# A change to a kernel

A Trainium2 kernel in raw Bass. Each change is traced through the code before it is run; then its result is given, and at the end why.

## The inputs

From the reference program:

~~~python
kernel_name = 'mk_flamingo_gated_d1_seqx_r4_1186a5'
~~~

The reference program's inputs, by name, type and shape:

~~~text
x: float32 [32, 256, 256]
ctx_2048: float32 [32, 77, 512]
g_xattn: float32 [1]
g_ffn: float32 [1]
L0_xattn_Wq: float32 [256, 1024]
L0_xattn_Wkv: float32 [512, 2048]
L0_xattn_null_kv: float32 [2, 64]
L0_xattn_Wout: float32 [1024, 256]
L0_xattn_ln_scale: float32 [256]
L0_xattn_ln_bias: float32 [256]
L0_ffn_Wr: float32 [256, 32]
L0_ffn_br: float32 [32]
L0_ffn_Wg_s: float32 [256, 128]
L0_ffn_bg_s: float32 [128]
L0_ffn_Wu_s: float32 [256, 128]
L0_ffn_bu_s: float32 [128]
L0_ffn_Wd_s: float32 [128, 256]
L0_ffn_bd_s: float32 [256]
L0_ffn_Wg: float32 [32, 256, 128]
L0_ffn_bg: float32 [32, 128]
L0_ffn_Wu: float32 [32, 256, 128]
L0_ffn_bu: float32 [32, 128]
L0_ffn_Wd: float32 [32, 128, 256]
L0_ffn_bd: float32 [32, 256]
~~~

## The kernel

This version passes the check below. Parts that the changes do not touch are left out, as marked.

~~~python
from contextlib import ExitStack
import concourse.bass as bass
from concourse import mybir
F32 = mybir.dt.float32
F32R = mybir.dt.float32r
I32 = mybir.dt.int32
U32 = mybir.dt.uint32
ACT = mybir.ActivationFunctionType
ALU = mybir.AluOpType
AX = mybir.AxisListType
P = 128
B, N, D = 32, 256, 256
M, CTX = 77, 512
J = M + 1
HEADS, DH = 16, 64
INNER = HEADS * DH
PAIRS = HEADS // 2
HP = PAIRS // 2
TT = N // P
DC, CC = D // P, CTX // P
T = B * N
SCALE = DH ** -0.5
LN_EPS, OUT_EPS = 1e-5, 1e-6
ROUTED, TOPK = 32, 8
I = 128
EW = 2 * DC * I + D
PACKED = EW + 2
LOWEST = -3.0e38
PAGE = 512
PQ = PAGE // P
PAGES = T * TOPK // PAGE + ROUTED
ROW = D + ROUTED
FILL = 4
FIRST_FILLS = (ROUTED + FILL + FILL) // FILL
DENSE = T // PAGE
ROUNDS = DENSE + PAGES
DEPTH = 4
XT = 3
STACK = 3 * ROUTED + 2
CG, CBLOCKS = 8, 2
CGROUPS = B // CG
CROWS = CG * M
CBATCHES = CG // CBLOCKS
CCOLS = CROWS // CBLOCKS
CTILES = -(-CROWS // P)
CRING = ["K00", "K01", "C4"] + [f"K0{i}" for i in range(2, PAIRS)] + [f"K1{i}" for i in range(PAIRS)] + [
    "V00", "V01", "V10", "V11", "C0", "V20", "V21", "C1", "V30", "V31", "C2", "V40", "V41", "C3"]
CBANK = 8
PIECE, STAGES = 1024, 4
CTURN = -(-len(CRING) // CBANK) * CBANK
KPART = 2
CSLOTS = 2
RING = ["X", "N2", "Oa", "T0a", "T1a", "T1b", "Ob", "L", "Q0", "Q1", "-0", "PV0a", "PV0b", "R", "T2a", "T3a",
        "Q2", "T3b", "Q3", "-1", "PV1a", "PV1b", "-2", "-3"]
NBANK = 4
EVICTED = [n for n in RING if n[0] not in "OLR-"]
UNITS = 2 * TT
REST = J - DH
BUFFERS = 3
ROUTE = ["biased", "logits", "top", "without_top", "mask", "divisor", "affinity", "picked", "total", "placed", "next_end",
         "total_safe", "opened", "over", "page", "total_inv", "moved", "owner", "page_shift", "over_shift", "cursor", "grown",
         "slot", "scaled_inv", "key", "page_end", "top_key", "weight", "kept"]
def runs(name, b):
    if name[0] == "-":
        return False
    if name in ("N2", "L", "R"):
        return 2 <= b <= B + 1
    if name[0] == "O":
        return 1 <= b <= B
    return 0 <= b < B if name[0] in "TP" else -1 <= b < B - 1
def nth(names, name, b):
    return (b + 1) * len(names) + (names.index(name) + 1)
def split_product(eng, out, left, right, start=True, stop=True):
    eng.matmul(out, left[0], right[0], start=start, stop=False)
    eng.matmul(out, left[1], right[0], start=False, stop=False)
    return eng.matmul(out, left[0], right[1], start=False, stop=stop)
def routed(name, b):
    return (b - 2) * len(ROUTE) + ROUTE.index(name) + 1
def iterations(step):
    for b in range(-2, B + 2):
        step(b, b % 2, b // 2)
def counted(names, semaphore):
    left_out = [0]
    def skip():
        left_out[0] += 1
    def signal(instruction):
        instruction.then_inc(semaphore, 1 + left_out[0])
        left_out[0] = 0
    return skip, signal
def context_phase(nc, ctx, dram, wq, wo, blank):
    def sb(name, shape, dt=F32):
        return ctx.enter_context(nc.sbuf_tensor(name, shape, dt))
    def sem(name):
        return ctx.enter_context(nc.semaphore(name))
    ident = sb("ident0", [P, P])
    wkv = [sb(f"wkv_{s}", [P, CC, 2 * INNER], F32R) for s in "hl"]
    stage = [sb(f"stage{i}", [P, PIECE]) for i in range(STAGES)]
# ... lines 98 to 102 left out
    banks = [ctx.enter_context(nc.psum_tensor(f"bank{i}", [P, 512], F32)) for i in range(CBANK)]
# ... lines 104 to 117 left out
    def staged(i):
        shape = pieces[i][1][0].shape
        s = stage[i % STAGES][:, :]
        return s.rearrange("p (c n) -> p c n", c=shape[1]) if len(shape) == 3 else s
# ... lines 122 to 124 left out
    def size(t):
        return min(P, CROWS - t * P)
    def bank(name):
        return banks[CRING.index(name) % CBANK]
    def made_in(name, g):
        return g < CGROUPS - 1 if name in ("C0", "C1", "C2", "C3") else g >= 0
    def at(names, name, g):
        return (g + 1) * len(names) + names.index(name) + 1
    def key_unit(name, g):
        return PAIRS // KPART * (g * CBLOCKS + int(name[1])) + int(name[2]) // KPART
    halves = [(slice(0, DH), 0), (slice(DH, P), J)]
    def value_unit(name, g):
        return g * CTILES + int(name[1])
    with nc.Block() as block:
        @block.sync
        def _(sp):
            def load_rows(t, g):
                sp.dma_start(rows[0:size(t), t, :], ctx_rows[g * CROWS + t * P:g * CROWS + t * P + size(t), :]).then_inc(rows_loaded[t], 16)
            def load_piece(i):
                if i >= STAGES:
                    sp.wait_ge(w_lo, i - STAGES + 1)
                sp.dma_start(staged(i), pieces[i][0]).then_inc(w_loaded[i % STAGES], 16)
            def fill_pages(first, pages):
                rows = dram["pages"][first * PAGE:(first + pages) * PAGE, :].rearrange("(a p q) f -> p a q f", p=P, q=PQ)
                sp.dma_start(rows, blank[:, :, :].unsqueeze(1).broadcast_to([P, pages, PQ, ROW])).then_inc(filled, 16)
            for t in range(CTILES):
                load_rows(t, 0)
# ... lines 152 to 192 left out
        def _(pool):
            pool.memset(ident[:, :], 0.0).then_inc(made, 1)
            pool.wait_ge(made, 1)
            pool.affine_select(out=ident[:, :], in_=ident[:, :], compare_op=ALU.not_equal, fill=1.0, base=0,
                               pattern=[[-1, P]], channel_multiplier=1).then_inc(made, 1)
            for slot in keys:
                for tile in slot:
                    last = pool.memset(tile[:, :, :, :].rearrange("p b q j -> p (b q j)").bitcast(F32), 0.0)
            last.then_inc(keys_zeroed, 1)
            pool.memset(blank[:, :, :], 0.0).then_inc(blank_made, 1)
        @block.scalar
        def _(act):
            skip, signal = counted(CRING, hi)
            def split_high(i):
                _, dst, factor = pieces[i]
                act.wait_ge(w_loaded[i % STAGES], 16 * (i // STAGES + 1))
                act.activation(dst[0], staged(i), ACT.Copy, scale=factor).then_inc(w_hi, 1)
            def step(g):
                for name in CRING:
# ... lines 212 to 254 left out
            def split_low(i):
                _, dst, factor = pieces[i]
                dve.wait_ge(w_hi, i + 1)
                dve.scalar_tensor_tensor(out=dst[1], in0=staged(i), scalar=factor, in1=dst[0].bitcast(F32),
                                         op0=ALU.mult, op1=ALU.subtract).then_inc(w_lo, 1)
# ... lines 260 to 298 left out
        def _(pe):
            skip, signal = counted(CRING, full)
            def free(name, g):
                i, step = CRING.index(name) - CBANK, g
                while True:
                    if i < 0:
                        i, step = i + CTURN, step - 1
                    if step < -1:
                        return
                    if i < len(CRING) and made_in(CRING[i], step):
                        pe.wait_ge(lo, at(CRING, CRING[i], step))
                        return
                    i -= CBANK
            def step(g):
                for name in CRING:
# ... lines 314 to 318 left out
                    if name[0] == "C":
                        ahead = 0 if name == "C4" else 1
                        pe.wait_ge(rows_loaded[i], 16 * (g + ahead + 1))
                        for c in range(CC):
                            last = pe.transpose(ps[:, c * P:c * P + size(i)], rows[0:size(i), i, c * P:(c + 1) * P],
# ... lines 324 to 345 left out
def weight_views(w):
    return (w[:, 0:DC * I].rearrange("p (c i) -> p c i", c=DC), w[:, DC * I:2 * DC * I].rearrange("p (c i) -> p c i", c=DC),
            w[:, 2 * DC * I:EW])
def attention_phase(nc, ctx, dram, wq, wo, blank, opened_by, rows, kept_index, ahead):
    def sb(name, shape, dt=F32):
        return ctx.enter_context(nc.sbuf_tensor(name, shape, dt))
    def sem(name):
        return ctx.enter_context(nc.semaphore(name))
    ident = sb("ident", [P, P])
# ... lines 355 to 391 left out
    before = sb("before", [P, P], F32R)
# ... lines 393 to 423 left out
    sim = [ctx.enter_context(nc.psum_tensor(f"sim{i}", [P, 2, 512], F32)) for i in range(2)]
    ring = [ctx.enter_context(nc.psum_tensor(f"ring{i}", [P, 512], F32)) for i in range(NBANK)]
    const_loaded, null_loaded, zeroed, made = sem("const_loaded"), sem("null_v_loaded"), sem("zeroed"), sem("made")
    null_hi, null_lo, null_placed = sem("null_v_hi"), sem("null_v_lo"), sem("null_placed")
    gate_ready, rows_ready = sem("gate_ready"), sem("rows_ready")
    x_loaded, res_loaded = sem("x_loaded"), sem("res_loaded")
    keys_loaded = sem("keys_loaded")
    values_loaded = [sem(f"values_loaded_{s}") for s in "hl"]
    x1_stored = [sem(f"x1_stored{i}") for i in range(2)]
    weights_stored, scattered = ([sem(f"{n}{i}") for i in range(BUFFERS)] for n in ("weights_stored", "scattered"))
    x2_stored = sem("x2_stored")
    route_made, routing_set, filled = sem("route_made"), sem("routing_set"), sem("filled2")
    ahead_loaded, shared_gated, shared_hi = sem("ahead_loaded"), sem("shared_gated"), sem("shared_hi")
    shared_row_ready, stack_placed = sem("shared_row_ready"), sem("stack_placed")
    router_hi, router_lo, exp_logits_done = sem("router_hi"), sem("router_lo"), sem("exp_logits_done")
    ring_full, ring_hi, ring_lo = sem("ring_full"), sem("ring_hi"), sem("ring_lo")
    sim_full, max_done, exp_done = sem("sim_full"), sem("max_done"), sem("exp_done")
    inv_done, probs_ready = sem("inv_done"), sem("probs_ready")
    stats_done, aggregated, var_done, eps_done, rstd_done, shift_done, applied = (
        [sem(f"{n}{i}") for i in range(3)] for n in ("stats_done", "aggregated", "var_done", "eps_done", "rstd_done", "shift_done", "applied"))
    biased, scaled, summed = sem("biased"), sem("scaled"), sem("summed")
    x_tiles = dram["x"].rearrange("b (t p) d -> b p t d", p=P)
    x1_tiles = dram["x1"].rearrange("(b t p) d -> b p t d", t=TT, p=P)
    x2_cols = [dram[f"x2T_{s}"].rearrange("c p n -> p c n") for s in "hl"]
    weight_tiles = dram["weights"].rearrange("(b t p) e -> b p t e", t=TT, p=P)
    def main_values(part, pair):
        return v_main[part][:, pair, :]
    def rest_values(part, half, pair):
        return v_rest[part][0:PAIRS * REST, half, pair, :]
    def rest_place(part, head, first, count):
        col = head % 2 * DH
        return v_rest[part][head * REST + first:head * REST + first + count, :, head // 2, col:col + DH].bitcast(F32)
    def buffer(batch):
        return rows[batch % BUFFERS]
    def bank(name):
        return ring[RING.index(name) % NBANK]
    def scores(u):
        return sim[u % 2][:, :, 0:4 * J].rearrange("p a (h j) -> p a h j", j=J)
# ... lines 462 to 476 left out
    with nc.Block() as block:
        @block.sync
        def _(sp):
            def load_keys(batch):
                for part, name in zip(kT, ("keys_h", "keys_l")):
                    sp.dma_start(part[:, :, :].rearrange("p q j -> p (q j)").bitcast(F32), dram[name][batch]).then_inc(keys_loaded, 16)
            def load_values(batch):
                for part, name in enumerate(("values_h", "values_l")):
                    by_head = dram[name][batch * M:(batch + 1) * M, :].rearrange("m (f h d) -> m f h d", f=2, d=DH)
                    by_pair = dram[name][batch * M:(batch + 1) * M, :].rearrange("m (q s d) -> m q s d", s=2, d=DH)
                    for s in range(2):
                        sp.dma_start(v_main[part][s * DH:(s + 1) * DH, :, s * DH:(s + 1) * DH].bitcast(F32),
                                     by_pair[0:DH, :, s, :]).then_inc(values_loaded[part], 16)
                    for head in range(PAIRS):
                        sp.dma_start(rest_place(part, head, 0, REST - 1), by_head[DH:M, :, head, :]).then_inc(values_loaded[part], 16)
# ... lines 492 to 502 left out
            def place_null_values():
                sp.wait_ge(null_lo, 1)
                for part in range(2):
                    for head in range(PAIRS):
                        sp.dma_start(rest_place(part, head, REST - 1, 1),
                                     null_v_split[part][:, :].bitcast(F32).unsqueeze(1).broadcast_to([1, 2, DH])).then_inc(null_placed, 16)
            def load_ahead():
                for dst, name in zip(weight_views(shared), ("Wg_s", "Wu_s", "Wd_s")):
                    src = dram[name] if name == "Wd_s" else dram[name].rearrange("(c p) i -> p c i", p=P)
                    sp.dma_start(dst, src).then_inc(ahead_loaded, 16)
                for i in range(3):
                    sp.dma_start(bias_rows[i * ROUTED:(i + 1) * ROUTED, :], dram["bd"]).then_inc(ahead_loaded, 16)
                sp.dma_start(shared_row[:, :], dram["bd_s"].unsqueeze(0)).then_inc(ahead_loaded, 16)
                with nc.allow_non_contiguous_dma(reason="two columns of 128 elements"):
                    for i, name in enumerate(("bg_s", "bu_s")):
                        sp.dma_start(ahead["shared_bias"][:, i:i + 1], dram[name].unsqueeze(1)).then_inc(ahead_loaded, 16)
            def step(b, par, h):
                if b == B - 2:
# ... lines 521 to 533 left out
                if 0 <= b < PAGES // FILL - FIRST_FILLS:
                    if b > 0:
                        sp.wait_ge(filled, 16 * b)
                    blank_rows = dram["pages"][(FIRST_FILLS + b) * FILL * PAGE:(FIRST_FILLS + b + 1) * FILL * PAGE, :]
                    sp.dma_start(blank_rows.rearrange("(a p q) f -> p a q f", p=P, q=PQ),
                                 blank[:, :, :].unsqueeze(1).broadcast_to([P, FILL, PQ, ROW])).then_inc(filled, 16)
                if 0 <= b <= B - 2:
                    sp.wait_ge(sim_full, UNITS * (b + 1))
# ... lines 542 to 551 left out
                    sp.dma_start(weight_tiles[b - 2], buffer(b - 2)[:, :, D:ROW]).then_inc(weights_stored[(b - 2) % BUFFERS], 16)
            iterations(step)
            sp.wait_ge(x2_stored, 32 * B)
            for i in range(2):
                sp.wait_ge(x1_stored[i], 16 * (B // 2))
            for i in range(BUFFERS):
                sp.wait_ge(weights_stored[i], 16 * len(range(i, B, BUFFERS)))
                sp.wait_ge(scattered[i], 16 * TT * TOPK * len(range(i, B - 2, BUFFERS)))
            sp.wait_ge(shared_row_ready, 1)
            for i, part in enumerate(shared_row_split):
                sp.dma_start(ahead["bias_stack"][3 * ROUTED + i:3 * ROUTED + i + 1, :].bitcast(F32), part[:, :].bitcast(F32)).then_inc(stack_placed, 16)
            sp.wait_ge(stack_placed, 32)
            sp.wait_ge(ahead_loaded, 144)
        @block.gpsimd
        def _(pool):
            pool.memset(ident[:, :], 0.0).then_inc(made, 1)
            pool.wait_ge(made, 1)
            pool.affine_select(out=ident[:, :], in_=ident[:, :], compare_op=ALU.not_equal, fill=1.0, base=0,
                               pattern=[[-1, P]], channel_multiplier=1).then_inc(made, 1)
            pool.memset(minus_half[:, :], -0.5).then_inc(made, 1)
            for i, eps in enumerate((LN_EPS, OUT_EPS, LN_EPS)):
                pool.memset(eps_col[i][:, :], eps).then_inc(made, 1)
            pool.wait_ge(made, 6)
            for t in (*(v[:, :, :].rearrange("p q d -> p (q d)") for v in v_main),
                      *(v[:, :, :, :].rearrange("p f q d -> p (f q d)") for v in v_rest)):
                last = pool.memset(t.bitcast(F32), 0.0)
            last.then_inc(zeroed, 1)
            pool.memset(triangle[:, :], 1.0).then_inc(routing_set, 1)
            pool.wait_ge(routing_set, 1)
            pool.affine_select(out=triangle[:, :], in_=triangle[:, :], compare_op=ALU.is_gt, fill=0.0, base=0,
                               pattern=[[1, P]], channel_multiplier=-1).then_inc(routing_set, 1)
            pool.wait_ge(routing_set, 2)
            pool.tensor_copy(before[:, :], triangle[:, :]).then_inc(routing_set, 1)
            pool.memset(every[:, :].bitcast(F32), 1.0).then_inc(routing_set, 1)
            pool.memset(ones[:, :], 1.0).then_inc(routing_set, 1)
            pool.memset(cursor[:, :], 0.0).then_inc(routing_set, 1)
            pool.memset(page_end[:, :], 0.0).then_inc(routing_set, 1)
            pool.memset(page[1][:, :], -1.0).then_inc(routing_set, 1)
            def make_rstd(i, batch):
                pool.wait_ge(var_done[i], batch + 1)
                pool.tensor_tensor(var_eps[i][:, :], mean_var[i][:, :, 1], eps_col[i][:, :], ALU.add).then_inc(eps_done[i], 1)
                pool.wait_ge(eps_done[i], batch + 1)
                pool.tensor_tensor(rstd[i][:, :], var_eps[i][:, :], minus_half[:, :], ALU.pow).then_inc(rstd_done[i], 1)
                pool.wait_ge(rstd_done[i], batch + 1)
                pool.tensor_tensor(shift[i][:, :], minus_mean[i][:, :], rstd[i][:, :], ALU.mult).then_inc(shift_done[i], 1)
            def scatter(b, picks):
                batch = b - 3
                for k in picks:
                    at = batch * TT * TOPK + k
                    pool.indirect_dma_start(dram["pages"], bass.IndirectOffsetOnAxis(ap=kept_index[:, at:at + 1].bitcast(U32), axis=0),
                                            buffer(batch)[:, k // TOPK, :], None).then_inc(scattered[batch % BUFFERS], 16)
# ... lines 603 to 638 left out
        def _(act):
            skip, signal = counted(EVICTED, ring_hi)
            def place_null():
                act.wait_ge(null_loaded, 16)
                act.activation(null_v_split[0][:, :], null_v[:, :], ACT.Copy).then_inc(null_hi, 1)
            def prepare():
                act.wait_ge(const_loaded, 96)
                act.activation(gate[:, 1:2], gate[:, 0:1], ACT.Tanh).then_inc(gate_ready, 1)
                act.activation(gate2[:, 1:2], gate2[:, 0:1], ACT.Tanh).then_inc(gate_ready, 1)
                act.activation(router_w[:, :, 0, :], router[:, :, :], ACT.Copy).then_inc(router_hi, 1)
            def exp(u, b):
                act.wait_ge(max_done, UNITS * b + u + 1)
                if UNITS * b + u >= 2:
                    act.wait_ge(probs_ready, UNITS * b + u - 1)
                for h in range(PAIRS):
                    last = act.activation(exps[u % 2][:, h, :], scores(u)[:, h // 4, h % 4, :], ACT.Exp,
                                          bias=minus_max[u][:, h:h + 1], accum_out=row_sum[u][:, h:h + 1])
                last.then_inc(exp_done, 1)
            def high(name, b):
                if not runs(name, b):
                    return skip()
                act.wait_ge(ring_full, nth(RING, name, b))
                if name == "N2" and b >= 3:
                    act.wait_ge(x2_stored, 32 * (b - 2))
                src, dst = destination(name)
                signal(act.activation(dst[0], src, ACT.Copy))
            def apply(i, out, src, batch):
                act.wait_ge(shift_done[i], batch + 1)
                for t in range(TT):
                    last = act.activation(out[:, t, :], src(t), ACT.Identity, bias=shift[i][:, t:t + 1], scale=rstd[i][:, t:t + 1])
                last.then_inc(applied[i], 1)
            def step(b, par, h):
                here = 0 <= b <= B - 1
                if b == -1:
                    place_null()
                if b == 0:
                    prepare()
                if b == B + 1:
                    act.wait_ge(shared_gated, 1)
                    act.activation(ahead["shared_split"][0][:, :], shared[:, :], ACT.Copy).then_inc(shared_hi, 1)
                    act.activation(ahead["bias_stack"][0:3 * ROUTED, :], bias_rows[:, :], ACT.Copy).then_inc(shared_hi, 1)
                    act.activation(shared_row_split[0][:, :], shared_row[:, :], ACT.Copy).then_inc(shared_hi, 1)
                if -1 <= b <= B - 2:
                    if b >= 0:
                        act.wait_ge(ring_full, nth(RING, "X", b - 1))
                    apply(0, xn, lambda t: x_in[:, t, :], b + 1)
                if 2 <= b <= B + 1:
                    if b - 2 >= BUFFERS:
                        act.wait_ge(scattered[(b - 2) % BUFFERS], 16 * TT * TOPK * ((b - 2) // BUFFERS))
                    apply(2, buffer(b - 2)[:, :, 0:D], lambda t: x1[par][:, t, :], b - 2)
# ... lines 689 to 709 left out
        def _(dve):
            skip, signal = counted(EVICTED, ring_lo)
            def split_null():
                dve.wait_ge(null_hi, 1)
                dve.tensor_tensor(null_v_split[1][:, :], null_v[:, :], null_v_split[0][:, :].bitcast(F32), ALU.subtract).then_inc(null_lo, 1)
            def prepare():
                dve.wait_ge(gate_ready, 2)
                for row in (scale_row, bias_row):
                    dve.tensor_scalar(row[:, :], row[:, :], gate[:, 1:2], None, ALU.mult).then_inc(rows_ready, 1)
                dve.wait_ge(router_hi, 1)
                dve.tensor_tensor(router_w[:, :, 1, :], router[:, :, :], router_w[:, :, 0, :].bitcast(F32), ALU.subtract).then_inc(router_lo, 1)
            def maximum(u, b):
                dve.wait_ge(sim_full, UNITS * b + u + 1)
                dve.tensor_reduce(minus_max[u][:, :].rearrange("p (a h) -> p a h", a=2), scores(u), AX.X,
                                  ALU.max, negate=True).then_inc(max_done, 1)
# ... lines 725 to 737 left out
            def statistics(i, src, batch):
                if batch:
                    dve.wait_ge(applied[i], batch)
                for t in range(TT):
                    last = dve.bn_stats(stats[i][:, t, :], src(t))
                last.then_inc(stats_done[i], 1)
                dve.wait_ge(stats_done[i], batch + 1)
                for t in range(TT):
                    last = dve.bn_aggr(mean_var[i][:, t, :], stats[i][:, t, :])
                last.then_inc(aggregated[i], 1)
                dve.wait_ge(aggregated[i], batch + 1)
                dve.tensor_scalar(minus_mean[i][:, :], mean_var[i][:, :, 0], -1.0, None, ALU.mult).then_inc(var_done[i], 1)
            def each_tile(row):
                return row[:, :].unsqueeze(1).broadcast_to([P, TT, ROUTED])
            def made_by(step, b):
                dve.wait_ge(route_made, routed(step, b))
# ... lines 754 to 839 left out
            def low(name, b):
                if not runs(name, b):
                    return skip()
                dve.wait_ge(ring_hi, nth(EVICTED, name, b))
                src, dst = destination(name)
                signal(dve.tensor_tensor(dst[1], src, dst[0].bitcast(F32), ALU.subtract))
            def step(b, par, h):
# ... lines 847 to 851 left out
                if b == B + 1:
# ... lines 853 to 860 left out
                    dve.tensor_tensor(ahead["bias_stack"][low_rows, :], bias_rows[low_rows, :],
                                      ahead["bias_stack"][low_rows, :].bitcast(F32), ALU.subtract)
                    dve.tensor_tensor(shared_row_split[1][:, :], shared_row[:, :], shared_row_split[0][:, :].bitcast(F32),
                                      ALU.subtract).then_inc(shared_row_ready, 1)
                if here:
                    maximum(0, b)
# ... lines 867 to 903 left out
        def _(pe):
            skip, signal = counted(RING, ring_full)
            def similarity(u, b):
                n = UNITS * b + u
                pe.wait_ge(ring_lo, nth(EVICTED, "Q3", b - 1))
                pe.wait_ge(keys_loaded, 32 * (b + 1))
                if n >= 2:
                    pe.wait_ge(exp_done, n - 1)
                tt, half = u % 2, u // 2
                for i in range(HP):
                    pair = half * HP + i
                    last = split_product(pe, sim[u % 2][:, i // 2, (i % 2) * 2 * J:(i % 2 + 1) * 2 * J],
                                         [t[:, pair, tt * P:(tt + 1) * P] for t in qT], [t[:, pair, :] for t in kT])
                last.then_inc(sim_full, 1)
            def accumulate(out, products):
                for k, (left, right) in enumerate(products):
                    last = split_product(pe, out, left, right, start=k == 0, stop=k == len(products) - 1)
                return last
# ... lines 922 to 939 left out
            def output(name, b, par):
# ... lines 941 to 1004 left out
                else:
                    pe.wait_ge(applied[2], b - 1)
                    for c in range(DC):
                        for t in range(TT):
                            last = pe.transpose(ps[:, c * N + t * P:c * N + (t + 1) * P], buffer(b - 2)[:, t, c * P:(c + 1) * P], ident[:, :])
                signal(last)
            pe.wait_ge(made, 2)
            def step(b, par, h):
                here = 0 <= b <= B - 1
                if here:
                    similarity(0, b)
                    similarity(1, b)
                for name in RING if b >= -1 else ():
                    output(name, b, par)
                    if name == "Oa" and here:
                        similarity(2, b)
                        similarity(3, b)
            iterations(step)
def expert_phase(nc, ctx, dram, opened_by, rows, kept_index, ahead):
    def sb(name, shape, dt=F32):
        return ctx.enter_context(nc.sbuf_tensor(name, shape, dt))
    def sem(name):
        return ctx.enter_context(nc.semaphore(name))
    ident = sb("ident2", [P, P])
    shared_split, bias_stack, shared_bias = ahead["shared_split"], ahead["bias_stack"], ahead["shared_bias"]
    expert_no = sb("expert_no", [P, ROUTED])
    page_no = sb("page_no", [P, 2])
    hit = sb("hit", [P, B * ROUTED])
    owner_sum = sb("owner_sum", [P, 2])
    owner_wide = sb("owner_wide", [P, 2, P])
    owner_row = sb("owner_row", [1, PAGES], I32)
    owner = sb("owner", [P, PAGES])
    xin = [sb(f"xin{i}", [P, PQ, ROW]) for i in range(DEPTH)]
    weights = [sb(f"weights{i}", [P, PQ, STACK]) for i in range(DEPTH)]
    w_raw = [sb(f"w_raw{i}", [P, PACKED]) for i in range(DEPTH)]
    w_split = [[sb(f"w{i}_{s}", [P, EW], F32R) for s in "hl"] for i in range(DEPTH)]
    xT = [[sb(f"xT{i}_{s}", [P, DC, PAGE], F32R) for s in "hl"] for i in range(XT)]
    weightT = [sb(f"weightT{i}", [STACK, PAGE], F32R) for i in range(DEPTH)]
    act_gate = [sb(f"act_gate{i}", [P, PAGE]) for i in range(2)]
    hidden = [sb(f"hidden{i}", [P, PAGE]) for i in range(2)]
    hid = [[sb(f"hid{i}_{s}", [P, PAGE], F32R) for s in "hl"] for i in range(2)]
    y = [sb(f"y{i}", [P, PQ, D]) for i in range(DEPTH)]
    pick = sb("pick", [P, PQ, ROUTED])
    row_weight = [sb(f"row_weight{i}", [P, PQ]) for i in range(DEPTH)]
    parts = [sb(f"parts{i}", [P, TOPK + 1, D]) for i in range(TT)]
    out_rows = [sb(f"out_rows{i}", [P, D]) for i in range(TT)]
    xps = ctx.enter_context(nc.psum_tensor("xps", [P, DC, PAGE], F32))
    gu = [[ctx.enter_context(nc.psum_tensor(f"{n}{i}", [P, PAGE], F32)) for n in ("gate_ps", "up_ps")] for i in range(2)]
    yps = ctx.enter_context(nc.psum_tensor("yps", [P, PQ, D], F32))
    made, table_set, owner_found, owner_spread, owner_full, owner_ready = (
        sem(n) for n in ("made2", "table_set", "owner_found", "owner_spread", "owner_full", "owner_ready"))
# ... lines 1056 to 1060 left out
    xT_loaded = [sem(f"xT_loaded{i}") for i in range(XT)]
    x_full, x_hi, x_lo, w_hi, w_lo = (sem(n) for n in ("x_full", "x_hi", "x_lo", "w2_hi", "w2_lo"))
    gate_full, up_full, silu_done, hidden_ready, hid_hi, hid_lo, down_full = (
        sem(n) for n in ("gate_full", "up_full", "silu_done", "hidden_ready", "hid_hi", "hid_lo", "down_full"))
# ... lines 1065 to 1071 left out
    x2_cols = [dram[f"x2T_{s}"].rearrange("c p n -> p c n") for s in "hl"]
    x1_tiles = dram["x1"].rearrange("(n q p) d -> n p q d", q=PQ, p=P)
    weight_tiles = dram["weights"].rearrange("(n q p) e -> n p q e", q=PQ, p=P)
    page_rows = dram["pages"].rearrange("(n p q) f -> n p q f", q=PQ, p=P)
    result_rows = dram["results"].rearrange("(n p q) d -> n p q d", q=PQ, p=P)
    dense_tiles = dram["dense"].rearrange("(n q p) d -> n p q d", q=PQ, p=P)
    dense_rows = dram["dense"].rearrange("(b t p) d -> b t p d", t=TT, p=P)
    out_tiles = dram["out"].rearrange("b (t p) d -> b t p d", t=TT, p=P)
    first_turn = DENSE // DEPTH
    turns = ROUNDS // DEPTH
    LAG = first_turn + ROUTED // DEPTH + 2
    left = range(turns - LAG, B)
    def moved_by(turn, s, k):
        return turn + (s + k) // DEPTH, (s + k) % DEPTH
    def exists(turn, s, k):
        if not isinstance(turn, int):
            return True
        return 0 <= DEPTH * turn + s + k < ROUNDS
    def is_dense(turn):
        return isinstance(turn, int) and turn < first_turn
    def is_first_page(turn):
        return isinstance(turn, int) and turn == first_turn
    def number(turn, s):
        return DEPTH * turn + s
    def page_of(turn, s):
        return DEPTH * (turn - first_turn) + s
    def rounds(step):
        for turn in range(turns):
            for s in range(DEPTH):
                step(turn, s, turn - LAG if turn >= LAG else None)
    def is_zero(batch):
        return isinstance(batch, int) and batch == 0
    def x1_rows(s):
        return parts[s // 2][:, PQ * (s % 2):PQ * (s % 2 + 1), :]
    with nc.Block() as block:
        @block.sync
        def _(sp):
            def load_x2(n):
                if n >= XT:
                    sp.wait_ge(up_full, n - XT + 1)
                for cols, part in zip(x2_cols, xT[n % XT]):
                    sp.dma_start(part[:, :, :].bitcast(F32), cols[:, :, n * PAGE:(n + 1) * PAGE]).then_inc(xT_loaded[n % XT], 16)
            def load_weights(n):
                if n >= DEPTH:
                    sp.wait_ge(x_full, DC * (n - DEPTH + 1))
                sp.dma_start(weights[n % DEPTH][:, :, 0:ROUTED], weight_tiles[n]).then_inc(weights_loaded[n % DEPTH], 16)
            def load(turn, s):
                n = number(turn, s)
                j = page_of(turn, s)
                if not is_first_page(turn):
                    sp.wait_ge(row_ready, j - DEPTH + 1)
                    sp.wait_ge(x_full, DC * (n - DEPTH + 1))
                sp.dma_start(xin[s][:, :, :], page_rows[j]).then_inc(rows_loaded[s], 16)
                e = sp.value_load(owner_row[0:1, bass.ds(j, 1)], min_val=0, max_val=ROUTED - 1)
                if not is_first_page(turn):
                    sp.wait_ge(hidden_ready, n - DEPTH + 1)
                sp.dma_start(w_raw[s][:, :], dram["experts"][bass.ds(e, 1), :, :].rearrange("a p f -> p (a f)")).then_inc(w_loaded[s], 16)
            def load_x1(n):
                s = n % DEPTH
                if n >= DEPTH:
                    sp.wait_ge(dve_out, n - DEPTH + 1)
                sp.dma_start(x1_rows(s), x1_tiles[n]).then_inc(x1_loaded[s], 16)
            def store(turn, s):
                n = number(turn, s)
                if is_dense(turn):
                    sp.wait_ge(dve_out, n + 1)
                    sp.dma_start(dense_tiles[n], y[s][:, :, :]).then_inc(stored[s], 16)
                else:
                    sp.wait_ge(act_out, n - DENSE + 1)
                    sp.dma_start(result_rows[page_of(turn, s)], y[s][:, :, :]).then_inc(stored[s], 16)
            def load_dense(batch, t):
                if not is_zero(batch):
                    sp.wait_ge(combined[t], batch)
                sp.dma_start(parts[t][:, TOPK, :], dense_rows[batch, t]).then_inc(dense_loaded[t], 16)
            def store_out(batch, t):
                sp.wait_ge(combined[t], batch + 1)
                sp.dma_start(out_tiles[batch, t], out_rows[t][:, :]).then_inc(out_stored[t], 16)
# ... lines 1149 to 1191 left out
        def _(pool):
            pool.memset(ident[:, :], 0.0).then_inc(made, 1)
            pool.wait_ge(made, 1)
            pool.affine_select(out=ident[:, :], in_=ident[:, :], compare_op=ALU.not_equal, fill=1.0, base=0,
                               pattern=[[-1, P]], channel_multiplier=1).then_inc(made, 1)
            pool.iota(expert_no[:, :], [[1, ROUTED]], base=0, channel_multiplier=0, allow_small_or_imprecise_dtypes=True).then_inc(table_set, 1)
# ... lines 1198 to 1204 left out
            for batch in range(B):
                last_turn = min(batch + LAG - 2, turns - 1)
                done = dram["results"][0:DEPTH * (last_turn - first_turn + 1) * PAGE, :]
                for s in range(DEPTH):
                    pool.wait_ge(stored[s], 16 * (last_turn + 1))
# ... lines 1210 to 1215 left out
                                                bass.IndirectOffsetOnAxis(ap=kept_index[:, at:at + 1].bitcast(U32), axis=0)).then_inc(parts_loaded[t], 16)
        @block.scalar
        def _(act):
            def x_high(turn, s):
                m = number(turn, s)
                if is_dense(turn):
                    act.wait_ge(x_full, DC * (m + 1))
                    if m >= DEPTH:
                        act.wait_ge(down_full, 2 * (m - DEPTH + 1))
                    act.activation(weightT[s][:, :], xps[0:STACK, 0, :], ACT.Copy).then_inc(x_hi, DC)
                    return
                for c in range(DC):
                    act.wait_ge(x_full, DC * m + c + 1)
                    act.activation(xT[m % XT][0][:, c, :], xps[:, c, :], ACT.Copy).then_inc(x_hi, 1)
            def w_high(turn, s):
                act.wait_ge(w_loaded[s], 16 * (turn - first_turn + 1))
                if not is_first_page(turn):
                    act.wait_ge(down_full, 2 * (number(turn, s) - DEPTH + 1))
                act.activation(w_split[s][0][:, :], w_raw[s][:, 0:EW], ACT.Copy).then_inc(w_hi, 1)
            def evict(turn, s):
                m = number(turn, s)
                act.wait_ge(row_ready, m - DENSE + 1)
                act.wait_ge(stored[s], 16 * turn)
                for q in range(PQ):
                    if q % 2 == 0:
                        act.wait_ge(down_full, 2 * m + 1 + q // 2)
                    last = act.activation(y[s][:, q, :], yps[:, q, :], ACT.Copy, scale=row_weight[s][:, q:q + 1])
                last.then_inc(act_out, 1)
            def step(turn, s, batch=None):
# ... lines 1245 to 1259 left out
                if not (isinstance(n, int) and n < 2):
                    act.wait_ge(down_full, 2 * (n - 1))
                act.activation(hid[s % 2][0][:, :], hidden[s % 2][:, :], ACT.Copy).then_inc(hid_hi, 1)
            x_high(0, 0)
            rounds(step)
# ... lines 1265 to 1267 left out
        def _(dve):
            def x_low(turn, s):
                m = number(turn, s)
                if is_dense(turn):
                    dve.wait_ge(x_hi, DC * (m + 1))
                    low_rows = slice(ROUTED, 2 * ROUTED)
                    dve.tensor_tensor(weightT[s][low_rows, :], xps[low_rows, 0, :], weightT[s][low_rows, :].bitcast(F32),
                                      ALU.subtract).then_inc(x_lo, DC)
                    return
                for c in range(DC):
                    dve.wait_ge(x_hi, DC * m + c + 1)
                    dve.tensor_tensor(xT[m % XT][1][:, c, :], xps[:, c, :], xT[m % XT][0][:, c, :].bitcast(F32),
                                      ALU.subtract).then_inc(x_lo, 1)
            def spread(n):
                dve.wait_ge(weights_loaded[n % DEPTH], 16 * (n // DEPTH + 1))
                w = weights[n % DEPTH]
                dve.tensor_copy(w[:, :, ROUTED:3 * ROUTED].rearrange("p q (a e) -> p q a e", a=2),
                                w[:, :, 0:ROUTED].unsqueeze(2).broadcast_to([P, PQ, 2, ROUTED])).then_inc(weights_spread, 1)
            def w_low(turn, s):
                dve.wait_ge(w_hi, page_of(turn, s) + 1)
                dve.tensor_tensor(w_split[s][1][:, :], w_raw[s][:, 0:EW], w_split[s][0][:, :].bitcast(F32), ALU.subtract).then_inc(w_lo, 1)
            def evict(turn, s):
                m = number(turn, s)
                dve.wait_ge(x1_loaded[s], 16 * (turn + 1))
                dve.wait_ge(down_full, 2 * (m + 1))
                if turn > 0:
                    dve.wait_ge(stored[s], 16 * turn)
                for a in range(0, PQ, 2):
                    last = dve.tensor_tensor(y[s][:, a:a + 2, :], yps[:, a:a + 2, :], x1_rows(s)[:, a:a + 2, :], ALU.add)
                last.then_inc(dve_out, 1)
            def weigh(turn, s):
                j = page_of(turn, s)
                dve.wait_ge(rows_loaded[s], 16 * (turn - first_turn + 1))
                dve.scalar_tensor_tensor(out=pick[:, :, :], in0=expert_no[:, :].unsqueeze(1).broadcast_to([P, PQ, ROUTED]),
                                         scalar=owner[:, bass.ds(j, 1)], in1=xin[s][:, :, D:ROW],
                                         op0=ALU.is_equal, op1=ALU.mult).then_inc(picked, 1)
                dve.wait_ge(picked, j + 1)
                dve.tensor_reduce(row_weight[s][:, :], pick[:, :, :], AX.X, ALU.add).then_inc(row_ready, 1)
            def sum_half(batch, t):
                dve.wait_ge(parts_loaded[t], 16 * TOPK * (batch + 1))
                dve.tensor_tensor(parts[t][:, 0:4, :], parts[t][:, 0:4, :], parts[t][:, 4:8, :], ALU.add).then_inc(half_summed[t], 1)
            def sum_rest(batch, t):
                dve.wait_ge(half_summed[t], batch + 1)
                dve.tensor_tensor(parts[t][:, 0:2, :], parts[t][:, 0:2, :], parts[t][:, 2:4, :], ALU.add).then_inc(summed_four[t], 1)
                dve.wait_ge(summed_four[t], batch + 1)
                dve.tensor_tensor(parts[t][:, 0, :], parts[t][:, 0, :], parts[t][:, 1, :], ALU.add).then_inc(summed_eight[t], 1)
                dve.wait_ge(summed_eight[t], batch + 1)
                dve.wait_ge(dense_loaded[t], 16 * (batch + 1))
                if not is_zero(batch):
                    dve.wait_ge(out_stored[t], 16 * batch)
                dve.tensor_tensor(out_rows[t][:, :], parts[t][:, 0, :], parts[t][:, TOPK, :], ALU.add).then_inc(combined[t], 1)
            def combine(batch, s):
                if s >= 2:
                    (sum_half if s == 2 else sum_rest)(batch, 0)
                elif not is_zero(batch):
                    (sum_half if s == 0 else sum_rest)(batch - 1, 1)
            def step(turn, s, batch=None):
# ... lines 1325 to 1333 left out
                if n == 1:
                    dve.wait_ge(owner_full, 1)
                    dve.tensor_copy(owner[:, :], xps[:, 1, 0:PAGES]).then_inc(owner_ready, 1)
                    dve.tensor_copy(owner_row[:, :], xps[0:1, 1, 0:PAGES]).then_inc(owner_ready, 1)
                if n + 2 < DENSE:
                    spread(n + 2)
# ... lines 1340 to 1342 left out
                dve.wait_ge(up_full, n + 1)
                bias = shared_bias[:, 1:2] if is_dense(turn) else w_raw[s][:, EW + 1:EW + 2]
                dve.scalar_tensor_tensor(out=hidden[s % 2][:, :], in0=gu[s % 2][1][:, :], scalar=bias, in1=act_gate[s % 2][:, :],
                                         op0=ALU.add, op1=ALU.mult).then_inc(hidden_ready, 1)
                if exists(turn, s, 2) and not is_dense(moved_by(turn, s, 2)[0]):
                    w_low(*moved_by(turn, s, 2))
                dve.wait_ge(hid_hi, n + 1)
                dve.tensor_tensor(hid[s % 2][1][:, :], hidden[s % 2][:, :], hid[s % 2][0][:, :].bitcast(F32), ALU.subtract).then_inc(hid_lo, 1)
            for w in weights:
                dve.memset(w[:, :, 3 * ROUTED:STACK], 1.0)
            for n in range(2):
                spread(n)
            x_low(0, 0)
            for i in range(2):
                dve.wait_ge(table_set, 2)
                if i:
                    dve.wait_ge(owner_found, 1)
                dve.scalar_tensor_tensor(out=hit[:, :].rearrange("p (b e) -> p b e", b=B),
                                         in0=opened_by[:, :].rearrange("p (b e) -> p b e", b=B), scalar=page_no[:, i:i + 1],
# ... lines 1362 to 1375 left out
        def _(pe):
            def turn_rows(turn, s):
                m = number(turn, s)
                if is_dense(turn):
                    pe.wait_ge(weights_spread, m + 1)
                else:
                    if m == DENSE:
                        pe.wait_ge(owner_ready, 2)
                    pe.wait_ge(rows_loaded[s], 16 * (turn - first_turn + 1))
                if not (isinstance(m, int) and m == 0):
                    pe.wait_ge(x_lo, DC * m)
                if is_dense(turn):
                    for q in range(PQ):
                        last = pe.transpose(xps[0:STACK, 0, q * P:(q + 1) * P], weights[s][:, q, :], ident[:, :])
                    last.then_inc(x_full, DC)
                    return
                for c in range(DC):
                    for q in range(PQ):
                        last = pe.transpose(xps[:, c, q * P:(q + 1) * P], xin[s][:, q, c * P:(c + 1) * P], ident[:, :])
                    last.then_inc(x_full, 1)
            def gate_up(turn, s):
                n = number(turn, s)
                if is_dense(turn):
# ... lines 1399 to 1411 left out
            def down(turn, s):
# ... lines 1413 to 1421 left out
                w = shared_split if is_dense(turn) else w_split[s]
                for q in range(PQ):
                    cols = slice(q * P, (q + 1) * P)
                    last = split_product(pe, yps[:, q, :], [h[:, cols] for h in hid[s % 2]], [t[:, 2 * DC * I:EW] for t in w],
                                         start=True, stop=not is_dense(turn))
                    if is_dense(turn):
                        last = pe.matmul(yps[:, q, :], weightT[s][:, cols], bias_stack[:, :], start=False, stop=True)
                    if q % 2 == 1:
                        last.then_inc(down_full, 1)
            def step(turn, s, batch=None):
                if exists(turn, s, 1):
                    turn_rows(*moved_by(turn, s, 1))
                if exists(turn, s, 0):
                    gate_up(turn, s)
                if exists(turn, s, -1):
                    down(*moved_by(turn, s, -1))
                if turn == 0 and s == 0:
                    pe.wait_ge(owner_spread, 1)
                    pe.transpose(xps[:, 1, 0:P], owner_wide[:, 0, :], ident[:, :])
                    pe.transpose(xps[:, 1, P:PAGES], owner_wide[0:PAGES - P, 1, :],
                                 ident[0:PAGES - P, 0:PAGES - P]).then_inc(owner_full, 1)
            pe.wait_ge(made, 2)
            turn_rows(0, 0)
            rounds(step)
            step(turns, 0)
def layer(nc, dram):
    with ExitStack() as across:
        def sb(name, shape, dt=F32):
            return across.enter_context(nc.sbuf_tensor(name, shape, dt))
        opened_by = sb("opened_by", [P, B * ROUTED])
        rows = [sb(f"rows{i}", [P, TT, ROW]) for i in range(BUFFERS)]
        kept_index = sb("kept_index", [P, B * TT * TOPK], I32)
        ahead = {"shared_split": [sb(f"shared_{s}", [P, EW], F32R) for s in "hl"],
                 "shared_bias": sb("shared_bias", [P, 2]),
                 "bias_stack": sb("bias_stack", [STACK, D], F32R)}
        with ExitStack() as weights:
            blank = weights.enter_context(nc.sbuf_tensor("blank", [P, PQ, ROW], F32))
            wq = [weights.enter_context(nc.sbuf_tensor(f"wq_{s}", [P, DC, INNER], F32R)) for s in "hl"]
            wo = [weights.enter_context(nc.sbuf_tensor(f"wo_{s}", [P, PAIRS, D], F32R)) for s in "hl"]
            with ExitStack() as ctx:
                context_phase(nc, ctx, dram, wq, wo, blank)
            with ExitStack() as ctx:
                attention_phase(nc, ctx, dram, wq, wo, blank, opened_by, rows, kept_index, ahead)
        with ExitStack() as ctx:
            expert_phase(nc, ctx, dram, opened_by, rows, kept_index, ahead)
INPUTS = {"x": "x", "ctx_2048": "ctx", "g_xattn": "g_xattn", "g_ffn": "g_ffn", "L0_xattn_Wq": "Wq", "L0_xattn_Wkv": "Wkv",
          "L0_xattn_null_kv": "null_kv", "L0_xattn_Wout": "Wout", "L0_xattn_ln_scale": "ln_scale", "L0_xattn_ln_bias": "ln_bias",
          **{f"L0_ffn_{n}": n for n in ("Wr", "br", "Wg_s", "bg_s", "Wu_s", "bu_s", "Wd_s", "bd_s", "bd")}}
def kernel(**inputs):
# ... lines 1471 to 1480 left out
    for name, array in arrays.items():
        dram[name[3:]] = nc.dram_tensor(name, array.shape, F32, kind="ExternalInput").ap()
    dram["out"] = nc.dram_tensor("out_dram", (B, N, D), F32, kind="ExternalOutput").ap()
    dram["x1"] = nc.dram_tensor("x1_dram", (T, D), F32, kind="Internal").ap()
    for part in "hl":
        dram[f"keys_{part}"] = nc.dram_tensor(f"keys_{part}_dram", (B, P, PAIRS * 2 * J), F32, kind="Internal").ap()
        dram[f"values_{part}"] = nc.dram_tensor(f"values_{part}_dram", (B * M, INNER), F32, kind="Internal").ap()
        dram[f"x2T_{part}"] = nc.dram_tensor(f"x2T_{part}_dram", (DC, P, T), F32, kind="Internal").ap()
    dram["weights"] = nc.dram_tensor("weights_dram", (T, ROUTED), F32, kind="Internal").ap()
    dram["pages"] = nc.dram_tensor("pages_dram", (PAGES * PAGE, ROW), F32, kind="Internal").ap()
    dram["dense"] = nc.dram_tensor("dense_dram", (T, D), F32, kind="Internal").ap()
    dram["results"] = nc.dram_tensor("results_dram", (PAGES * PAGE, D), F32, kind="Internal").ap()
# ... lines 1493 to 1495 left out
~~~

## The check

Each version is built for the chip and then run in the instruction-level simulator with its race detector on. The run must end, and the outputs must be finite and agree with the reference within bounds. A version can fail by a data race, a semaphore race, a deadlock, NaN or inf, wrong values, a read of memory that it has not written, or a refusal by the build. The simulator fills memory that was never written with NaN and refuses most reads of bytes that still belong to an earlier tile.

## Change 1, to the kernel above

~~~diff
--- before.py
+++ after.py
@@ -36,7 +36,7 @@
 ROUNDS = DENSE + PAGES
 DEPTH = 4
 XT = 3
-STACK = 3 * ROUTED + 2
+ONES = slice(3 * ROUTED, 3 * ROUTED + 2)
 CG, CBLOCKS = 8, 2
 CGROUPS = B // CG
 CROWS = CG * M
@@ -434,7 +434,7 @@
     x2_stored = sem("x2_stored")
     route_made, routing_set, filled = sem("route_made"), sem("routing_set"), sem("filled2")
     ahead_loaded, shared_gated, shared_hi = sem("ahead_loaded"), sem("shared_gated"), sem("shared_hi")
-    shared_row_ready, stack_placed = sem("shared_row_ready"), sem("stack_placed")
+    shared_row_ready, stack_cleared, stack_placed = sem("shared_row_ready"), sem("stack_cleared"), sem("stack_placed")
     router_hi, router_lo, exp_logits_done = sem("router_hi"), sem("router_lo"), sem("exp_logits_done")
     ring_full, ring_hi, ring_lo = sem("ring_full"), sem("ring_hi"), sem("ring_lo")
     sim_full, max_done, exp_done = sem("sim_full"), sem("max_done"), sem("exp_done")
@@ -558,6 +558,7 @@
                 sp.wait_ge(weights_stored[i], 16 * len(range(i, B, BUFFERS)))
                 sp.wait_ge(scattered[i], 16 * TT * TOPK * len(range(i, B - 2, BUFFERS)))
             sp.wait_ge(shared_row_ready, 1)
+            sp.wait_ge(stack_cleared, 1)
             for i, part in enumerate(shared_row_split):
                 sp.dma_start(ahead["bias_stack"][3 * ROUTED + i:3 * ROUTED + i + 1, :].bitcast(F32), part[:, :].bitcast(F32)).then_inc(stack_placed, 16)
             sp.wait_ge(stack_placed, 32)
@@ -576,6 +577,7 @@
                       *(v[:, :, :, :].rearrange("p f q d -> p (f q d)") for v in v_rest)):
                 last = pool.memset(t.bitcast(F32), 0.0)
             last.then_inc(zeroed, 1)
+            pool.memset(ahead["bias_stack"][:, :].bitcast(F32), 0.0).then_inc(stack_cleared, 1)
             pool.memset(triangle[:, :], 1.0).then_inc(routing_set, 1)
             pool.wait_ge(routing_set, 1)
             pool.affine_select(out=triangle[:, :], in_=triangle[:, :], compare_op=ALU.is_gt, fill=0.0, base=0,
@@ -676,6 +678,7 @@
                 if b == B + 1:
                     act.wait_ge(shared_gated, 1)
                     act.activation(ahead["shared_split"][0][:, :], shared[:, :], ACT.Copy).then_inc(shared_hi, 1)
+                    act.wait_ge(stack_cleared, 1)
                     act.activation(ahead["bias_stack"][0:3 * ROUTED, :], bias_rows[:, :], ACT.Copy).then_inc(shared_hi, 1)
                     act.activation(shared_row_split[0][:, :], shared_row[:, :], ACT.Copy).then_inc(shared_hi, 1)
                 if -1 <= b <= B - 2:
@@ -1035,11 +1038,11 @@
     owner_row = sb("owner_row", [1, PAGES], I32)
     owner = sb("owner", [P, PAGES])
     xin = [sb(f"xin{i}", [P, PQ, ROW]) for i in range(DEPTH)]
-    weights = [sb(f"weights{i}", [P, PQ, STACK]) for i in range(DEPTH)]
+    weights = [sb(f"weights{i}", [P, PQ, P]) for i in range(DEPTH)]
     w_raw = [sb(f"w_raw{i}", [P, PACKED]) for i in range(DEPTH)]
     w_split = [[sb(f"w{i}_{s}", [P, EW], F32R) for s in "hl"] for i in range(DEPTH)]
     xT = [[sb(f"xT{i}_{s}", [P, DC, PAGE], F32R) for s in "hl"] for i in range(XT)]
-    weightT = [sb(f"weightT{i}", [STACK, PAGE], F32R) for i in range(DEPTH)]
+    weightT = [sb(f"weightT{i}", [P, PAGE], F32R) for i in range(DEPTH)]
     act_gate = [sb(f"act_gate{i}", [P, PAGE]) for i in range(2)]
     hidden = [sb(f"hidden{i}", [P, PAGE]) for i in range(2)]
     hid = [[sb(f"hid{i}_{s}", [P, PAGE], F32R) for s in "hl"] for i in range(2)]
@@ -1222,7 +1225,7 @@
                     act.wait_ge(x_full, DC * (m + 1))
                     if m >= DEPTH:
                         act.wait_ge(down_full, 2 * (m - DEPTH + 1))
-                    act.activation(weightT[s][:, :], xps[0:STACK, 0, :], ACT.Copy).then_inc(x_hi, DC)
+                    act.activation(weightT[s][:, :], xps[:, 0, :], ACT.Copy).then_inc(x_hi, DC)
                     return
                 for c in range(DC):
                     act.wait_ge(x_full, DC * m + c + 1)
@@ -1349,7 +1352,8 @@
                 dve.wait_ge(hid_hi, n + 1)
                 dve.tensor_tensor(hid[s % 2][1][:, :], hidden[s % 2][:, :], hid[s % 2][0][:, :].bitcast(F32), ALU.subtract).then_inc(hid_lo, 1)
             for w in weights:
-                dve.memset(w[:, :, 3 * ROUTED:STACK], 1.0)
+                dve.memset(w[:, :, ONES.stop:], 0.0)
+                dve.memset(w[:, :, ONES], 1.0)
             for n in range(2):
                 spread(n)
             x_low(0, 0)
@@ -1386,7 +1390,7 @@
                     pe.wait_ge(x_lo, DC * m)
                 if is_dense(turn):
                     for q in range(PQ):
-                        last = pe.transpose(xps[0:STACK, 0, q * P:(q + 1) * P], weights[s][:, q, :], ident[:, :])
+                        last = pe.transpose(xps[:, 0, q * P:(q + 1) * P], weights[s][:, q, :], ident[:, :])
                     last.then_inc(x_full, DC)
                     return
                 for c in range(DC):
@@ -1453,7 +1457,7 @@
         kept_index = sb("kept_index", [P, B * TT * TOPK], I32)
         ahead = {"shared_split": [sb(f"shared_{s}", [P, EW], F32R) for s in "hl"],
                  "shared_bias": sb("shared_bias", [P, 2]),
-                 "bias_stack": sb("bias_stack", [STACK, D], F32R)}
+                 "bias_stack": sb("bias_stack", [P, D], F32R)}
         with ExitStack() as weights:
             blank = weights.enter_context(nc.sbuf_tensor("blank", [P, PQ, ROW], F32))
             wq = [weights.enter_context(nc.sbuf_tensor(f"wq_{s}", [P, DC, INNER], F32R)) for s in "hl"]
~~~

### Trace

1. The hunks in order.
 - `STACK = 3 * ROUTED + 2` (98) goes and `ONES = slice(96, 98)` arrives.
 - The attention phase gains the semaphore `stack_cleared`.
 - The sync queue waits `stack_cleared >= 1` before its two DMAs into `bias_stack` rows 96 and 97.
 - Pool gains a zero memset of all of `bias_stack`, incrementing `stack_cleared`.
 - ACT waits `stack_cleared >= 1` before its Copy into rows 0 to 95.
 - `weights{i}` widens from [128, 4, 98] to [128, 4, 128], and `weightT{i}` goes from 98 to 128 partitions.
 - `x_high` copies all 128 partitions of `xps[:, 0, :]`.
 - DVE zeroes columns 98 to 127 of each `weights` buffer and sets columns 96 and 97 to 1.0.
 - The dense transpose writes `xps[:, 0, ...]` on 128 partitions.
 - `bias_stack` grows from 98 to 128 partitions.

2. Names. Does a printed line still use `STACK`? The printed uses were the `weights` and `weightT` shapes, the `x_high` source, the memset, the transpose output and the `bias_stack` shape. Each is replaced by a hunk. `STAGES` is another name. `ONES.stop` is 98, so `w[:, :, ONES.stop:]` has 30 columns and `w[:, :, ONES]` has 2. Nothing is left dangling in print.

3. Space. `weights{i}` goes from 4·98·4 = 1568 to 4·128·4 = 2048 bytes per partition, so four of them add 1920. `weightT` and `bias_stack` gain partitions only, which costs no bytes per partition.
 The buffers that live across phases take 4096 (`opened_by`) + 6912 (`rows`) + 2048 (`kept_index`) + 6144 (`shared_split`) + 8 + 1024 = 20232.
 The expert buffers come to: tables and `hit` 7056 with PAGES = 160; `xin` 18432; `weights` 8192; `w_raw` 12320; `w_split` 24576; `xT` 24576; `weightT` 8192; `act_gate` and `hidden` 8192; `hid` 8192; `y` 16384; `pick` and `row_weight` 576; `parts` 18432; `out_rows` 2048. That is 157168.
 The printed total is about 177400 bytes. The Trainium skill (SBUF page) gives about 208 KiB usable per partition, or 212992 bytes. There is ample room even with small padding.

4. Who writes `bias_stack` rows 98 to 127 before the PE reads them? The matmul `pe.matmul(yps[:, q, :], weightT[s][:, cols], bias_stack[:, :], start=False, stop=True)` now contracts over 128 partitions. The new `pool.memset(ahead["bias_stack"][:, :].bitcast(F32), 0.0).then_inc(stack_cleared, 1)` covers every row and all 256 columns. The sync queue waits for that increment inside the attention block, before the expert phase starts. Rows 98 to 127 hold zero, under the same tensor name.

5. Can that memset wipe out a later value? There are three other writers.
 - ACT at b = B+1 = 33 executes `act.wait_ge(stack_cleared, 1)` directly before its Copy into `[0:3 * ROUTED, :]`, so the Copy follows the memset.
 - Sync executes `sp.wait_ge(stack_cleared, 1)` before both DMAs, so rows 96 and 97 are written after the zeros. It still waits `stack_placed` 32 before leaving.
 - DVE subtracts in place on `low_rows` of `bias_stack`. Its wait is in lines 853 to 860, left out and unchanged. The DVE operation reads the ACT result, and ACT's own wait precedes that result, so any order after ACT carries the order after Pool.

 No writer escapes.

6. Could the new waits deadlock or be met wrongly? `stack_cleared` has one increment, by 1, from one Pool instruction, and both waits ask for 1. Pool reaches the memset after `pool.wait_ge(made, 6)`. The increments for that are its own: 1 + 1 + 1 + 3 = 6. Nothing before it depends on ACT at b = 33 or on the end of the sync queue, so there is no cycle. The `shared_hi` increments are the same three in the same order. One more semaphore beside some seventy is below the 256 on the core, of which some are reserved.

7. Does the inserted memset disturb its Pool neighbours? `last.then_inc(zeroed, 1)` stands before it, and `routing_set` starts after it with its own waits. The memset touches only `bias_stack`, in SBUF, 128 partitions from 0, 4-byte elements. Pool may not touch PSUM, and this does not. It is legal.

8. `weights` contents. DVE runs, for each of four buffers, a zero memset of columns 98..127 and a one memset of 96..97. The ranges are disjoint, so their mutual order is immaterial. `spread(n)` writes 32..95 and the sync load writes 0..31. The union is 0..127, so the transpose finds no NaN.
 Are the memsets done when PE reads? PE waits `weights_spread >= m + 1`. For m = 0 that increment sits on `spread(0)`, issued after all eight memsets. The Trainium skill (tensor and PSUM pages) gives VectorE a strict FIFO queue, and the vector page says an operation normally does not start until the previous pipe empties. That page also warns that a same-engine read-after-write is unsafe; `spread` reads only columns 0..31, which no memset writes, so the warning does not bite. For m = 3, `spread(3)` comes later still. For m = 4 buffer 0 is reused: `load_weights` waits `x_full` 2·1, rewrites only 0..31, and columns 96..127 keep their constants. At m = 15 the same holds for buffer 3.

9. The transpose. `weights[s][:, q, :]` is [128, 128], `ident` is [128, 128], and the output is 128 partitions by 128 columns. Four of them fill 512 fp32, exactly the bank of `xps[:, 0, :]`. The quadrants written were 0..3 already with 98 rows (96 and 97 lie in quadrant 3), so no new bank or quadrant is touched. The write waits `x_lo >= 2·m`. DVE's `x_low` waits `x_hi` first, so the ACT read of the previous turn is finished too. The owner transposes and DVE's copies use `xps[:, 1, ...]`, the other bank.

10. `weightT`. ACT reads `xps[:, 0, :]` after `x_full >= 2·(m+1)`; that increment is on the last of the four transposes, and the Trainium skill states that matmuls complete in program order. All 128 partitions by 512 columns were therefore written. DVE rewrites rows 32..63 after `x_hi`. Overwriting at m >= 4 waits `down_full >= 2·(m − 3)`, so `down(m − 4)` has read it. Parts of `down` and its first waits are left out and unchanged; the ACT write of rows 98..127 is the same instruction that wrote 0..97, so the same increment covers it.

11. Values. Rows 96 and 97 of `weightT` are ones against the high and low parts of the shared bias row; rows 98..127 are 0 × 0. The sum is the old 98-term sum plus 30 zero products. A Copy of 0 and 1 into F32R is exact. Could the F32 bitcast memset be an illegal source for an F32R operand? The key tiles and `every` are set through the same kind of bitcast memset, the destination bytes are zero in either type, and the matmul operands keep type F32R and start at partition 0.

12. Weighing. The riskiest new access is PE's read of `bias_stack` rows 98..127, together with the possibility of the zeroing landing over placed rows. `stack_cleared` on the memset, with the ACT and sync waits, closes both. Columns 98..127 of `weights` are closed by `dve.memset(w[:, :, ONES.stop:], 0.0)` ahead of `spread`. No fault was found; the remaining doubt is confined to unseen lines. The forecast is a pass.

Verdict before the run: it passes the check (chance of passing: 93 in 100).

### Result

The version passed the check. It also gave the right result on a Trainium2 chip.

## Why change 1 passed

A near version failed with a data race:

~~~text
RaceCondition: Serialization hazard (Pool instruction with Q7 core 6 writing SBUF partitions 96-111 then Pool instruction with Q7 core 0 writing SBUF partitions 96-111): the earlier instruction is Pool instruction #22 and engine Pool is only synchronized with Pool instructions through #18 when the current instruction issues; two Q7 cores both reading, or both writing, the same 16 SBUF partitions at the same time can corrupt data and hang the Pool engine (seen on trn2 hardware). Make the Pool engine wait for the earlier instruction's completion before it issues the current one.
Earlier instruction:
[cut]
~~~

From that version to this one:

~~~diff
--- before.py
+++ after.py
@@ -578,5 +578,5 @@
                 last = pool.memset(t.bitcast(F32), 0.0)
             last.then_inc(zeroed, 1)
-            pool.memset(ahead["bias_stack"][3 * ROUTED:, :].bitcast(F32), 0.0).then_inc(stack_cleared, 1)
+            pool.memset(ahead["bias_stack"][:, :].bitcast(F32), 0.0).then_inc(stack_cleared, 1)
             pool.memset(triangle[:, :], 1.0).then_inc(routing_set, 1)
             pool.wait_ge(routing_set, 1)
@@ -679,4 +679,5 @@
                     act.wait_ge(shared_gated, 1)
                     act.activation(ahead["shared_split"][0][:, :], shared[:, :], ACT.Copy).then_inc(shared_hi, 1)
+                    act.wait_ge(stack_cleared, 1)
                     act.activation(ahead["bias_stack"][0:3 * ROUTED, :], bias_rows[:, :], ACT.Copy).then_inc(shared_hi, 1)
                     act.activation(shared_row_split[0][:, :], shared_row[:, :], ACT.Copy).then_inc(shared_hi, 1)
@@ -1352,5 +1353,5 @@
                 dve.tensor_tensor(hid[s % 2][1][:, :], hidden[s % 2][:, :], hid[s % 2][0][:, :].bitcast(F32), ALU.subtract).then_inc(hid_lo, 1)
             for w in weights:
-                dve.memset(w[:, :, ONES.start:], 0.0)
+                dve.memset(w[:, :, ONES.stop:], 0.0)
                 dve.memset(w[:, :, ONES], 1.0)
             for n in range(2):
~~~

The easiest place to break was the new Pool memset of `bias_stack`, which sits among Pool memsets of whole tiles that start at partition 0, with no wait in between. What keeps it right is `pool.memset(ahead["bias_stack"][:, :].bitcast(F32), 0.0)`: it starts at partition 0, as its neighbours do, so each Q7 core keeps its own 16 partitions.

The near version zeroed `[3 * ROUTED:, :]`, which starts at partition 96. The cores are counted from the operand's start partition, as the message shows, so core 0 took partitions 96-111, which core 6 serves in an operand that starts at partition 0. The message names that pair: core 6 in instruction #22, then core 0, with Pool synchronised only through #18. The current instruction is this memset: it is the only Pool instruction that the diff changes, and core 0 at partition 96 needs an operand that starts there. #22 is likely the last `v_rest` memset; the message is cut before its operand. The buffers differ, but the message's rule concerns partitions, and issue order does not hold one core back for another. `zeroed` is incremented there, but Pool does not wait on it before the next memset.

Starting at 0 makes the memset cover rows 0 to 95, which ACT also writes. The added `act.wait_ge(stack_cleared, 1)` before ACT's Copy orders the two; the version without that wait is not run.

The trace in hindsight. The forecast was right. Steps 4 and 5 decided it: every row of `bias_stack` is zeroed, and the ACT and sync waits keep later values. Step 7 came to the critical neighbour and noted "128 partitions from 0", but judged only operand legality and touched buffers. It did not say that this start keeps the Q7 cores apart, so the risk shown by the near version was closed by a recorded fact, not by a stated reason. Recounting gives 157168, 20232 and 177400 bytes, and 6 increments of `made`. Step 5 (DVE's wait) and step 10 (parts of `down`) rested on left-out lines; the pass settles both for the simulator, and the chip run also gave the right result.

To carry over. When a Pool memset is added beside other Pool instructions with no wait between them, compare the operands' start partitions, even for different buffers. If it is widened to start at 0, check that later writers of the added rows wait for it.
